# Mixture-of-experts, masked squared-score attention and softmax attention blocks on a token batch

A Trainium2 kernel in raw Bass, and a series of changes to it. Each change is traced through the code, then its result is given.

The kernel keeps the token matrix `x` in SBUF and passes it through mixture, attention and `hla_block` stages, each with its own layer norm and its own engine programs ordered by counting semaphores. `hla_block` makes `NC` = 4 trips of 512 tokens, and each trip handles `HP` = 8 head pairs in `UN` = 16 turns `u`. The tensor engine projects q, k and v into `PS` banks 0 and 1, forms scores in banks 2 and 3, squares the masked scores into banks 4 and 5 and applies them to `V` in banks 6 and 7. The scalar engine empties the projections into `qT`, `kT`, `qkhi` and `V` and makes `Ahi`, while the vector engine masks and computes the remainders `qklo` and `Alo`. Buffers `qT`, `kT`, `qkhi`, `qklo`, `Am`, `Ahi`, `Alo` and `Wm` have two slots each, and waits on `s_evac`, `s_qklo`, `s_A`, `s_Am`, `s_Alo`, `s_W`, `s_Wm` and `s_O` guard their filling and reuse.

## The inputs

The reference program's inputs, by name, type and shape:

~~~text
L0_attn_x: float32 [8, 256, 128]
L0_attn_W_q: float32 [128, 1024]
L0_attn_W_k: float32 [128, 1024]
L0_attn_W_v: float32 [128, 1024]
L0_attn_W_o: float32 [1024, 128]
L0_ffn_Wr: float32 [128, 8]
L0_ffn_norm_w: float32 [8, 128]
L0_ffn_Wg: float32 [8, 128, 256]
L0_ffn_Wu: float32 [8, 128, 256]
L0_ffn_Wd: float32 [8, 256, 128]
L0_ffn_f_norm: float32 [128]
L0_ffn_fWg: float32 [128, 64]
L0_ffn_fWu: float32 [128, 64]
L0_ffn_fWd: float32 [64, 128]
L1_attn_W_q: float32 [128, 128]
L1_attn_W_k: float32 [128, 128]
L1_attn_W_v: float32 [128, 128]
L1_attn_W_o: float32 [128, 128]
L1_ffn_gate_w: float32 [128, 8]
L1_ffn_gate_b: float32 [8]
L1_ffn_sh_w1: float32 [128, 512]
L1_ffn_sh_b1: float32 [512]
L1_ffn_sh_w2: float32 [512, 128]
L1_ffn_sh_b2: float32 [128]
L1_ffn_ew1: float32 [8, 128, 512]
L1_ffn_eb1: float32 [8, 512]
L1_ffn_ew2: float32 [8, 512, 128]
L1_ffn_eb2: float32 [8, 128]
~~~

## The kernel

This version passes the check below. Parts that the changes do not touch are left out, as marked.

~~~python
from contextlib import ExitStack
import concourse.bass as bass
from concourse import mybir
F32 = mybir.dt.float32
F32R = mybir.dt.float32r
BF16 = mybir.dt.bfloat16
ALU = mybir.AluOpType
ACT = mybir.ActivationFunctionType
AX = mybir.AxisListType
P = 128
NB, T = 8, 256
NT = NB * T // P
TOK = NB * T
W512 = 512
NC = TOK // W512
NE = 8
SEQ = NE + 1
CAP = 512
NM = 4
MISC = 8
LN_EPS = 1e-5
RMS_EPS = 1e-6
def layer_norm(nc, g, sb, sem, mixture, split=True):
# ... lines 24 to 37 left out
    def pool_part(pool):
        pool.memset(eps_ln[:], LN_EPS).then_inc(s_eps, 1)
        pool.memset(eps_rms[:], RMS_EPS).then_inc(s_eps, 1)
    def act_part(act):
# ... lines 42 to 48 left out
        for k in range(NC):
            cols = slice(k * W512, (k + 1) * W512)
            act.wait_ge(s_tr, k + 1)
            act.activation(g["xT"][:, cols], PS[:, k, :], ACT.Copy).then_inc(s_xT, 1)
            if split:
                act.activation(g["xhi"][:, cols], PS[:, k, :], ACT.Copy).then_inc(s_xT, 1)
    def dve_part(dve):
        n = [0]
        def then(ins):
            n[0] += 1
            ins.then_inc(s_ln, 1)
            dve.wait_ge(s_ln, n[0])
# ... lines 61 to 64 left out
        dve.tensor_tensor(m2[:], st[:, :, 2], st[:, :, 5], ALU.add)
        then(dve.tensor_tensor(diff[:], st[:, :, 1], st[:, :, 4], ALU.subtract))
        then(dve.tensor_tensor(diff[:], diff[:], diff[:], ALU.mult))
        then(dve.scalar_tensor_tensor(out=m2[:], in0=diff[:], scalar=P / 4.0, in1=m2[:],
# ... lines 69 to 81 left out
        def low(k):
            cols = slice(k * W512, (k + 1) * W512)
            dve.wait_ge(s_xT, 2 * (k + 1))
            dve.tensor_tensor(g["xlo"][:, cols], g["xT"][:, cols], g["xhi"][:, cols].bitcast(F32),
                              ALU.subtract).then_inc(s_xlo, 1)
        for t in range(NT):
            dve.tensor_scalar(xr[:, t, :], x[:, t, :], mean[:, t:t + 1], row_scale[:, t:t + 1],
                              ALU.subtract, ALU.mult).then_inc(s_xr, 1)
            if split and t % 4 == 3 and t > 8:
                low(t // 4 - 2)
# ... lines 92 to 94 left out
    def pe_part(pe):
        for t in range(NT):
            pe.wait_ge(s_xr, t + 1)
            ins = pe.transpose(PS[:, t // 4, (t % 4) * P:(t % 4 + 1) * P], xr[:, t, :], g["ident"][:])
            if t % 4 == 3:
                ins.then_inc(s_tr, 1)
    return pool_part, act_part, dve_part, pe_part, rms, s_xT, s_xlo
def mixture_block(nc, g, tag, kind, weights):
    x, xr, PS = g["x"], g["xr"], g["PS"]
    A = kind == "A"
    NF = 2 if A else 4
    NF0 = 1 if A else 4
    QF = 2 if A else 1
    UP = NM * P
    WC = UP + NF * P + MISC
    LAST = SEQ - 1
    with ExitStack() as c:
        def sb(name, shape, dt=F32):
            return c.enter_context(nc.sbuf_tensor(f"{tag}_{name}", shape, dt))
        def sem(name):
            return g["sem"](f"{tag}_{name}")
        pool_norm, act_norm, dve_norm, pe_norm, rms, s_xT, s_xlo = layer_norm(nc, g, sb, sem, kind)
        lg, ex, pr, top, sel, rank = (sb(n, [P, NT, NE]) for n in ("lg", "ex", "pr", "top", "sel", "rank"))
        mx, sm, rs = (sb(n, [P, NT]) for n in ("mx", "sm", "rs"))
# ... lines 119 to 129 left out
        wrow = [sb(f"wrow{i}", [P, TOK]) for i in range(3)]
        gate = [sb(f"gate{i}", [P, NF, W512]) for i in range(2)] if A else None
        hid = [sb(f"hid{i}", [P, NF, W512]) for i in range(2)]
        hhi = [sb(f"hhi{i}", [P, NF, W512], F32R) for i in range(2)]
        hlo = [sb(f"hlo{i}", [P, NF, W512], F32R) for i in range(2)]
        part = [sb(f"part{i}", [P, W512]) for i in range(2)]
        acc = sb("acc", [P, TOK])
        kept = sb("kept", [P, TOK])
# ... lines 138 to 165 left out
        SPLIT = 6 if A else 5
        n_first, n_second = (1, 2) if A else (2, 1)
        block = c.enter_context(nc.Block())
        def banks(n):
            return QF * feats(n)
        def feats(n):
            return 0 if isinstance(n, int) and n == 0 else NC * NF0 + (n - 1) * (NC * NF)
        def low(engine, n, k):
# ... lines 174 to 177 left out
            for m in range(nf):
                engine.wait_ge(s_hhi if A else s_gelu, feats(n) + nf * k + m + 1)
                engine.tensor_tensor(hlo[k % 2][:, m, :], hid[k % 2][:, m, :], hhi[k % 2][:, m, :].bitcast(F32),
                                     ALU.subtract).then_inc(s_lo, 1)
        @block.sync
        def _(sp):
            def load(n, i):
                sp.dma_start(raw[i][:], weights[bass.ds(n, 1)].rearrange("a p c -> (a p) c")).then_inc(s_raw[i], 16)
            load(0, 0)
            load(1, 1)
            with sp.Fori(2, LAST, 2) as n:
                sp.wait_ge(s_down, 4 * n - 4)
                load(n, 0)
                sp.wait_ge(s_down, 4 * n)
                load(n + 1, 1)
            sp.wait_ge(s_down, 4 * LAST - 4)
            load(LAST, 0)
        @block.gpsimd
        def _(pool):
            one = g["ones"][:, 0:1]
            def split(n, i, reused):
                at = n * SPLIT
                pool.wait_ge(s_raw[i], 8 * n + (16 if i == 0 else 8))
                if reused:
# ... lines 202 to 214 left out
                pool.tensor_tensor(dnhi[i][:], dn, one.to_broadcast([P, NF * P]), ALU.mult).then_inc(s_split, 1)
                pool.wait_ge(s_split, at + SPLIT - 2)
                pool.tensor_tensor(uplo[i][:], src, uphi[i][:].bitcast(F32), ALU.subtract).then_inc(s_split, 1)
                pool.tensor_tensor(dnlo[i][:], dn, dnhi[i][:].bitcast(F32), ALU.subtract).then_inc(s_split, 1)
                if A:
                    pool.wait_ge(s_split, at + SPLIT - 1)
            def weigh_acc(k, cols):
                pool.wait_ge(s_part, 4 + k + 1)
                pool.wait_ge(s_rowc, k + 1)
                pool.tensor_tensor(acc[:, cols], acc[:, cols], wrow[1][:, cols], ALU.mult).then_inc(s_comb, 1)
# ... lines 225 to 235 left out
            def add_bias(k, cols):
                pool.wait_ge(s_rowc, 8 + k + 1)
                pool.wait_ge(s_acc, 4 + k)
                pool.tensor_tensor(acc[:, cols], acc[:, cols], wrow[2][:, cols], ALU.add).then_inc(s_comb, 1)
            def add_rows(k, cols):
                tiles = slice(4 * k, 4 * k + 4)
                by = (g["fscale"][:, tiles].unsqueeze(2) if A else half[:].unsqueeze(2)).to_broadcast([P, 4, P])
                pool.tensor_tensor(xr[:, tiles, :], xr[:, tiles, :], by, ALU.mult).then_inc(s_skip, 1)
                pool.wait_ge(s_skip, 2 * k + 1)
                pool.tensor_tensor(x[:, tiles, :], x[:, tiles, :], xr[:, tiles, :], ALU.add).then_inc(s_skip, 1)
            first_extra, second_extra = (weigh_acc, add_kept) if A else (add_kept, add_bias)
            def add(n, extra=None, count=0):
                for k in range(NC):
                    cols = slice(k * W512, (k + 1) * W512)
                    if extra:
                        extra(k, cols)
# ... lines 252 to 278 left out
        def _(pe):
            def group(k):
                return slice(k * W512, (k + 1) * W512)
            def up(n, i, k):
                nf = NF0 if isinstance(n, int) and n == 0 else NF
                if k == 0:
                    pe.wait_ge(s_split, n * SPLIT + SPLIT)
                if isinstance(n, int) and n == 0:
                    pe.wait_ge(s_xlo, k + 1)
                for m in range(QF * nf):
                    q = QF * nf * k + m
# ... lines 290 to 301 left out
            def down(n, i, k):
# ... lines 303 to 312 left out
                ins.then_inc(s_down, 1)
            def rows(at, which, reuse):
                for k in range(NC):
                    if reuse or k >= 2:
                        pe.wait_ge(s_rowc, at + k - 1)
                    pe.matmul(PS[:, 2 + k % 2, :], which[:], g["wT"][:, group(k)], start=True, stop=True).then_inc(s_row, 1)
            def one_pass(n, i):
                up(n, i, 0)
                down(n - 1, 1 - i, NC - 1)
                rows(4 * n, pick[i], True)
                for k in range(1, NC):
                    up(n, i, k)
                    down(n, i, k - 1)
# ... lines 326 to 387 left out
        def _(act):
            def copy_rows(at, i, reuse=False):
                if reuse:
                    act.wait_ge(s_part, at - 4)
                    if i == 1:
                        act.wait_ge(s_comb, 4 * n_first)
                for k in range(NC):
                    act.wait_ge(s_row, at + k + 1)
                    act.activation(wrow[i][:, k * W512:(k + 1) * W512], PS[:, 2 + k % 2, :], ACT.Copy).then_inc(s_rowc, 1)
            def step(n, i, k):
                first = isinstance(n, int) and n == 0
# ... lines 399 to 415 left out
                if A:
                    if not (first and k < 2):
                        act.wait_ge(s_down, 4 * n + k - 1)
                    for m in range(nf):
                        act.wait_ge(s_gu, feats(n) + nf * k + m + 1)
                        act.activation(hhi[k % 2][:, m, :], hid[k % 2][:, m, :], ACT.Copy).then_inc(s_hhi, 1)
            def one_pass(n, i):
                step(n, i, 0)
                copy_rows(4 * n, i, True)
                for k in range(1, NC):
                    step(n, i, k)
# ... lines 427 to 433 left out
            for k in range(NC):
                act.wait_ge(s_wtr, k + 1)
                act.activation(g["wT"][:, k * W512:(k + 1) * W512], PS[0:32, 2 + k % 2, :], ACT.Copy).then_inc(s_wT, 1)
            step(2, 0, 0)
            copy_rows(0, 1)
# ... lines 439 to 449 left out
        def _(dve):
            n_rt = [0]
            def then(ins):
                n_rt[0] += 1
                ins.then_inc(s_rt, 1)
                dve.wait_ge(s_rt, n_rt[0])
            def over(a):
                return a.unsqueeze(2).to_broadcast([P, NT, NE])
            def route_logits():
# ... lines 459 to 465 left out
                then(dve.tensor_reduce(mx[:], lg[:], AX.X, ALU.max))
                dve.tensor_tensor(lg[:], lg[:], over(mx[:]), ALU.subtract).then_inc(s_lmax, 1)
            def route_softmax():
                dve.wait_ge(s_ex, 1)
                then(dve.tensor_reduce(sm[:], ex[:], AX.X, ALU.add))
                then(dve.reciprocal(rs[:], sm[:]))
                then(dve.tensor_tensor(pr[:], ex[:], over(rs[:]), ALU.mult))
# ... lines 473 to 486 left out
            def route_chosen():
                dve.wait_ge(s_sel, 1)
                then(dve.tensor_tensor(pr[:], pr[:], sel[:], ALU.mult))
                then(dve.tensor_reduce(sm[:], pr[:], AX.X, ALU.add))
            def route_places():
# ... lines 492 to 495 left out
                then(dve.tensor_copy(tot[:], PS[:, 3, NT * NE:2 * NT * NE].rearrange("p (t e) -> p t e", e=NE)))
                then(dve.tensor_tensor(rank[:], cum, tot[:], ALU.subtract))
                a, b = tot, tmp
                step = 1
# ... lines 500 to 505 left out
            def route_weights():
# ... lines 507 to 522 left out
                dve.tensor_copy(wpack[:, :, 0:16], whi[:].bitcast(F32))
                dve.tensor_tensor(wpack[:, :, 16:32], wfull[:], whi[:].bitcast(F32), ALU.subtract).then_inc(s_wp, 1)
            def hidden(n, k):
                first = isinstance(n, int) and n == 0
                nf = NF0 if first else NF
                if A:
                    for m in range(nf):
                        at = feats(n) + nf * k + m
                        q = 2 * (nf * k + m) + 1
                        dve.wait_ge(s_gelu, at + 1)
                        dve.wait_ge(s_ring, banks(n) + q + 1)
                        dve.tensor_tensor(hid[k % 2][:, m, :], gate[k % 2][:, m, :], PS[:, 4 + q % 4, :],
                                          ALU.mult).then_inc(s_gu, 1)
            def weigh(n, i, k):
                cols = slice(k * W512, (k + 1) * W512)
                zero, one = (isinstance(n, int) and n == m for m in (0, 1))
                dve.wait_ge(s_down, 4 * n + k + 1)
# ... lines 540 to 547 left out
            def one_pass(n, i):
                for k in range(NC):
                    hidden(n, k)
                    low(dve, n, k)
                    if k:
                        weigh(n, i, k - 1)
                    else:
                        weigh(n - 1, 1 - i, NC - 1)
# ... lines 556 to 572 left out
            early(0, 3)
            route_top(1)
            early(1, 0)
            route_chosen()
            early(1, 1)
            route_places()
            early(1, 2)
            route_weights()
            early(1, 3)
            one_pass(2, 0)
            with dve.Fori(3, LAST - 1, 2) as n:
                one_pass(n, 1)
                one_pass(n + 1, 0)
            one_pass(LAST - 1, 1)
            one_pass(LAST, 0)
            weigh(LAST, 0, NC - 1)
            for k in range(NC):
                tiles = slice(4 * k, 4 * k + 4)
                dve.wait_ge(s_back, k + 1)
                got = PS[:, 4 + k, :].rearrange("p (t d) -> p t d", t=4)
                dve.scalar_tensor_tensor(out=x[:, tiles, :], in0=got, scalar=0.5, in1=x[:, tiles, :],
                                         op0=ALU.mult, op1=ALU.add).then_inc(s_fin, 1)
def hla_block(nc, g, tag, W):
    x, PS = g["x"], g["PS"]
    HP = 8
    UN = 2 * HP
    DK = 64
    BLK = 3 * P
    with ExitStack() as c:
        def sb(name, shape, dt=F32):
            return c.enter_context(nc.sbuf_tensor(f"{tag}_{name}", shape, dt))
        def sem(name):
            return g["sem"](f"{tag}_{name}")
        pool_norm, act_norm, dve_norm, pe_norm, _, s_xT, s_xlo = layer_norm(nc, g, sb, sem, None)
        w = {n: sb("w" + n, [P, HP * P]) for n in "qkv"}
        whi = {n: sb("whi" + n, [P, HP * P], F32R) for n in "qkv"}
        wlo = {n: sb("wlo" + n, [P, HP * P], F32R) for n in "qkv"}
        wo = sb("wo", [P, HP, P])
        xbhi, xblo = sb("xbhi", [P, W512], F32R), sb("xblo", [P, W512], F32R)
        V = sb("V", [P, 4, HP * P])
        qT = [sb(f"qT{i}", [P, W512]) for i in range(2)]
        kT = [sb(f"kT{i}", [P, W512]) for i in range(2)]
        qkhi = [sb(f"qkhi{i}", [P, 2, W512], F32R) for i in range(2)]
        qklo = [sb(f"qklo{i}", [P, 2, W512], F32R) for i in range(2)]
        Am = [sb(f"Am{i}", [P, 2, BLK]) for i in range(2)]
        Ahi = [sb(f"Ahi{i}", [P, 2, T], F32R) for i in range(2)]
        Alo = [sb(f"Alo{i}", [P, 2, T], F32R) for i in range(2)]
        Wm = [sb(f"Wm{i}", [P, 2, BLK]) for i in range(2)]
        OT = sb("OT", [P, HP, W512])
        s_w = {n: sem("s_w" + n) for n in "qkvo"}
        s_whi = sem("s_whi")
        s_wlo = sem("s_wlo")
        s_xb = sem("s_xb")
        s_proj = sem("s_proj")
        s_evac = sem("s_evac")
        s_qklo = sem("s_qklo")
        s_Ahi = sem("s_Ahi")
        s_Alo = sem("s_Alo")
        s_A = sem("s_A")
        s_Am = sem("s_Am")
        s_W = sem("s_W")
        s_Wm = sem("s_Wm")
        s_O = sem("s_O")
        s_OT = sem("s_OT")
        s_res = sem("s_res")
        block = c.enter_context(nc.Block())
        @block.sync
        def _(sp):
            for n in "qkv":
                sp.dma_start(w[n][:], W[n]).then_inc(s_w[n], 16)
            sp.dma_start(wo[:], W["o"]).then_inc(s_w["o"], 16)
        @block.gpsimd
        def _(pool):
            pool_norm(pool)
            for i, n in enumerate("qkv"):
                pool.wait_ge(s_w[n], 16)
                pool.tensor_tensor(whi[n][:], w[n][:], g["ones"][:, 0:1].to_broadcast([P, HP * P]),
                                   ALU.mult).then_inc(s_whi, 1)
                pool.wait_ge(s_whi, i + 1)
                pool.tensor_tensor(wlo[n][:], w[n][:], whi[n][:].bitcast(F32), ALU.subtract).then_inc(s_wlo, 1)
        @block.scalar
        def _(act):
            act_norm(act)
            with act.Fori(0, NC) as it:
                def copy(dst, j, bank):
                    act.wait_ge(s_proj, 26 * it + j + 1)
                    act.activation(dst, PS[:, bank, :], ACT.Copy).then_inc(s_evac, 1)
                def copy_qk(h):
                    j = 0 if h == 0 else 8 + 2 * h
                    if h >= 2:
                        act.wait_ge(s_A, 32 * it + 4 * (h - 1))
                    for i, full in ((0, qT), (1, kT)):
                        act.wait_ge(s_proj, 26 * it + j + i + 1)
                        act.activation(qkhi[h % 2][:, i, :], PS[:, i, :], ACT.Copy)
                        act.activation(full[h % 2][:], PS[:, i, :], ACT.Copy).then_inc(s_evac, 1)
                def high_a(u):
                    act.wait_ge(s_Am, 32 * it + 2 * u + 2)
                    if u >= 2:
                        act.wait_ge(s_W, 32 * it + 2 * u - 2)
                    act.activation(Ahi[u % 2][:], Am[u % 2][:, :, 0:T], ACT.Copy).then_inc(s_Ahi, 1)
                def copy_o(h):
                    act.wait_ge(s_O, UN * it + 2 * h + 2)
                    act.activation(OT[:, h, :], PS[:, 6 + h % 2, :], ACT.Copy).then_inc(s_OT, 1)
                copy_qk(0)
                for j in range(8):
                    copy(V[:, j // 2, j % 2 * W512:(j % 2 + 1) * W512], 2 + j, j % 2)
                copy_qk(1)
                high_a(0)
                high_a(1)
                for h in range(HP):
                    if h + 2 < HP:
                        copy_qk(h + 2)
                    if h + 1 < HP:
                        high_a(2 * h + 2)
                        high_a(2 * h + 3)
                    copy_o(h)
        @block.vector
        def _(dve):
            dve_norm(dve)
            dve.wait_ge(s_xlo, NC)
            with dve.Fori(0, NC) as it:
                dve.tensor_copy(xbhi[:], g["xhi"][:, bass.ds(it * W512, W512)]).then_inc(s_xb, 1)
                dve.tensor_copy(xblo[:], g["xlo"][:, bass.ds(it * W512, W512)]).then_inc(s_xb, 1)
                def mask(u, full, done, dst, bank, used):
                    for h in range(2):
                        n = 32 * it + 2 * u + h
                        dve.wait_ge(full, n + 1)
                        if used is not None:
                            dve.wait_ge(*used(h))
                        dve.tensor_tensor(dst[u % 2][:, h, :], PS[:, bank + h, 0:BLK], g["tri"][:],
                                          ALU.mult).then_inc(done, 1)
                def mask_a(u):
                    mask(u, s_A, s_Am, Am, 2, (lambda h: (s_W, 32 * it + 2 * u - 4 + h + 1)) if u >= 2 else None)
                def mask_w(u):
                    mask(u, s_W, s_Wm, Wm, 4, (lambda h: (s_O, UN * it + u - 1)) if u >= 2 else None)
                def low_qk(h):
                    j = 0 if h == 0 else 8 + 2 * h
                    for i, full in ((0, qT), (1, kT)):
                        dve.wait_ge(s_evac, 24 * it + j + i + 1)
                        if h >= 2:
                            dve.wait_ge(s_A, 32 * it + 4 * (h - 1))
                        dve.tensor_tensor(qklo[h % 2][:, i, :], full[h % 2][:], qkhi[h % 2][:, i, :].bitcast(F32),
                                          ALU.subtract).then_inc(s_qklo, 1)
                def low_a(u):
                    dve.wait_ge(s_Ahi, UN * it + u + 1)
                    if u >= 2:
                        dve.wait_ge(s_W, 32 * it + 2 * u - 2)
                    dve.tensor_tensor(Alo[u % 2][:], Am[u % 2][:, :, 0:T], Ahi[u % 2][:].bitcast(F32),
                                      ALU.subtract).then_inc(s_Alo, 1)
                low_qk(0)
                mask_a(0)
                low_a(0)
                low_qk(1)
                for u in range(UN):
                    if u + 1 < UN:
                        mask_a(u + 1)
                        if u % 2 == 0 and 2 <= u // 2 + 1 < HP:
                            low_qk(u // 2 + 1)
                        low_a(u + 1)
                    mask_w(u)
                for j in range(2):
                    dve.wait_ge(s_proj, 26 * it + 24 + j + 1)
                    rows = x[:, bass.ds(it * 4 + 2 * j, 2), :]
                    dve.tensor_tensor(rows, rows, PS[:, j, 0:2 * P].rearrange("p (t d) -> p t d", t=2),
                                      ALU.add).then_inc(s_res, 1)
        @block.tensor
        def _(pe):
            def proj(bank, lhs, rhs):
                (lh, ll), (rh, rl) = lhs, rhs
                pe.matmul(PS[:, bank, :], lh, rh, start=True, stop=False)
                pe.matmul(PS[:, bank, :], lh, rl, start=False, stop=False)
                pe.matmul(PS[:, bank, :], ll, rh, start=False, stop=True).then_inc(s_proj, 1)
            pe_norm(pe)
            pe.wait_ge(s_wlo, 3)
            pe.wait_ge(s_w["o"], 16)
            pe.wait_ge(s_xlo, NC)
            with pe.Fori(0, NC) as it:
                turn = bass.ds(it * W512, W512)
                def proj_qk(h):
                    j = 0 if h == 0 else 8 + 2 * h
                    for i, n in enumerate("qk"):
                        if j + i >= 2:
                            pe.wait_ge(s_evac, 24 * it + j + i - 1)
                        cols = slice(h * P, (h + 1) * P)
                        proj(i, (whi[n][:, cols], wlo[n][:, cols]), (g["xhi"][:, turn], g["xlo"][:, turn]))
                def proj_v(j):
                    rows, cols = slice(j // 2 * P, (j // 2 + 1) * P), slice(j % 2 * W512, (j % 2 + 1) * W512)
                    pe.wait_ge(s_evac, 24 * it + j + 1)
                    proj(j % 2, (xbhi[:, rows], xblo[:, rows]), (whi["v"][:, cols], wlo["v"][:, cols]))
                def scores(u):
                    h, b = divmod(u, 2)
                    pe.wait_ge(s_qklo, 2 * HP * it + 2 * h + 2)
                    for i in range(2):
                        if u:
                            pe.wait_ge(s_Am, 32 * it + 2 * u - 2 + i + 1)
                        d, at = slice(i * DK, (i + 1) * DK), b * T
                        k, q = kT[h % 2][d, :], qT[h % 2][d, :]
                        hi, lo = qkhi[h % 2][d, :, :], qklo[h % 2][d, :, :]
                        for n, (kk, qq) in enumerate(((hi, hi), (hi, lo), (lo, hi))):
                            pe.matmul(PS[:, 2 + i, 0:T], kk[:, 1, at:at + P], qq[:, 0, at:at + T],
                                      start=n == 0, stop=n == 2)
                        pe.matmul(PS[:, 2 + i, T:BLK], k[:, at + P:at + T], q[:, at + P:at + T],
                                  start=True, stop=True).then_inc(s_A, 1)
                def square(u):
                    pe.wait_ge(s_Alo, UN * it + u + 1)
                    for i in range(2):
                        if u:
                            pe.wait_ge(s_Wm, 32 * it + 2 * u - 2 + i + 1)
                        a = Am[u % 2][:, i, :]
                        hi, lo = Ahi[u % 2][:, i, :], Alo[u % 2][:, i, :]
                        for n, (aa, bb) in enumerate(((hi, hi), (hi, lo), (lo, hi))):
                            pe.matmul(PS[:, 4 + i, 0:T], aa[:, 0:P], bb, start=n == 0, stop=n == 2)
                        pe.matmul(PS[:, 4 + i, T:BLK], a[:, P:T], a[:, P:T], start=True, stop=False)
                        pe.matmul(PS[:, 4 + i, T:BLK], a[:, T:BLK], a[:, T:BLK],
                                  start=False, stop=True).then_inc(s_W, 1)
                def output(u):
                    h, b = divmod(u, 2)
                    if u == 0:
                        pe.wait_ge(s_evac, 24 * it + 10)
                    if b == 0 and h >= 2:
                        pe.wait_ge(s_OT, HP * it + h - 1)
                    pe.wait_ge(s_Wm, 32 * it + 2 * u + 2)
                    bank, at = PS[:, 6 + h % 2, :], b * T
                    for j in range(2):
                        for i in range(2):
                            d = slice(i * DK, (i + 1) * DK)
                            v = V[:, 2 * b + j, (2 * h + i) * DK:(2 * h + i + 1) * DK]
                            wm = Wm[u % 2][:, i, :]
                            src = wm[:, 0:T] if j == 0 else wm[:, T:BLK]
                            ins = pe.matmul(bank[d, at + j * P:at + T], v, src, start=(b == 0 and j == 0),
                                            stop=(b == 1 and j == 1), skip_group_check=True)
                    ins.then_inc(s_O, 1)
                pe.wait_ge(s_xb, 2 * it + 2)
                proj_qk(0)
                for j in range(8):
                    proj_v(j)
                scores(0)
                for u in range(UN):
                    if u % 2 == 0 and u // 2 + 1 < HP:
                        proj_qk(u // 2 + 1)
                    if u + 1 < UN:
                        scores(u + 1)
                    square(u)
                    if u:
                        output(u - 1)
                output(UN - 1)
                pe.wait_ge(s_OT, HP * it + HP)
                for j in range(2):
                    for t in range(2):
                        for h in range(HP):
                            rows = slice((2 * j + t) * P, (2 * j + t + 1) * P)
                            ins = pe.matmul(PS[:, j, t * P:(t + 1) * P], OT[:, h, rows], wo[:, h, :],
                                            start=(h == 0), stop=(h == HP - 1))
                    ins.then_inc(s_proj, 1)
def attention_block(nc, g, tag, W, cst):
    x, PS = g["x"], g["PS"]
    G, J = 4, 4
    H, DH = 16, 8
    SCALE = DH ** -0.5
    BLK = 3 * P
    with ExitStack() as c:
        def sb(name, shape, dt=F32):
            return c.enter_context(nc.sbuf_tensor(f"{tag}_{name}", shape, dt))
        def sem(name):
            return g["sem"](f"{tag}_{name}")
# ... lines 838 to 850 left out
        qk = sb("qk", [P, 2, T])
        qkhi, qklo = sb("qkhi", [P, 2, T], F32R), sb("qklo", [P, 2, T], F32R)
        S = [sb(f"S{i}", [P, 2, G, T], F32R) for i in range(2)]
        V = [sb(f"V{i}", [P, 2, H, 32]) for i in range(2)]
# ... lines 855 to 858 left out
        PT = sb("PT", [P, G, J, BLK])
        OT = sb("OT", [P, G, T])
        rden = sb("rden", [P, 2, H])
        at = sb("at", [P, 2, P])
        atT = sb("atT", [P, 2, P])
        s_w = sem("s_w")
        s_set = sem("s_set")
        s_setp = sem("s_setp")
        s_xb = sem("s_xb")
        s_proj = sem("s_proj")
        s_v = sem("s_v")
        s_rot = sem("s_rot")
# ... lines 871 to 888 left out
        SETUP = 8
        block = c.enter_context(nc.Block())
        @block.sync
        def _(sp):
            for dst, src in ((w, W), (cs, cst["cs"]), (spread, cst["spread"]), (unit, cst["unit"]), (maskf, cst["mask"])):
                sp.dma_start(dst[:], src).then_inc(s_w, 16)
        @block.gpsimd
        def _(pool):
            pool_norm(pool)
            for i in range(2):
                pool.memset(V[i][:], 0.0).then_inc(s_setp, 1)
            for i in range(2):
                pool.memset(mT[i][:].bitcast(F32), 0.0).then_inc(s_setp, 1)
        @block.scalar
        def _(act):
            def high(m):
                act.wait_ge(s_rot, 3 * m + 2)
                act.activation(qkhi[:], qk[:], ACT.Copy).then_inc(s_hi, 1)
            def split_values(m, i):
                act.wait_ge(s_proj, 2 * m + 2)
                act.activation(V[i][:, :, :, 0:DH], PS[:, 6, 0:T].rearrange("p (t h d) -> p t h d", t=2, d=DH),
                               ACT.Copy).then_inc(s_v, 1)
            def spread_copies(m, i, bs):
                for b in bs:
                    act.wait_ge(s_spread, 4 * m + b + 1)
                    act.activation(S[i][:, b % 2, b // 2 * 2:b // 2 * 2 + 2, :],
                                   PS[:, 7 - b % 2, :].rearrange("p (g t) -> p g t", g=2), ACT.Copy).then_inc(s_S, 1)
            def maxima(m, i):
                act.wait_ge(s_mtr, m + 1)
                act.activation(mT[i][0:32, P:BLK], PS[0:32, 6, 0:T], ACT.Copy).then_inc(s_mT, 1)
                act.activation(mT[i][0:32, 0:P], PS[0:32, 6, P:T], ACT.Copy).then_inc(s_mT, 1)
            def exps(n, bs):
                for b in bs:
                    act.wait_ge(s_s2, 8 * n + b + 1)
                    if not (isinstance(n, int) and n == 0):
                        act.wait_ge(s_pv, 4 * n - 3 + b // 2)
                    gq, j = b // 2, b % 2 * 2
                    act.activation(PT[:, gq, j:j + 2, :], PS[:, j:j + 2, P:W512], ACT.Exp, scale=SCALE).then_inc(s_p, 1)
            def transposed(t):
                act.wait_ge(s_atr, t + 1)
                act.activation(atT[:], PS[:, 4, 0:T].rearrange("p (t q) -> p t q", t=2), ACT.Copy).then_inc(s_atT, 1)
            def turn(n, i, front=True, tail=True):
                exps(n, (0,))
                if front:
                    high(n + 1)
                exps(n, (1,))
                if front:
                    split_values(n + 1, 1 - i)
                exps(n, (2,))
                if tail:
                    transposed(n - 1)
                if front:
                    spread_copies(n + 1, 1 - i, (0, 1))
                exps(n, (3,))
                if front:
                    spread_copies(n + 1, 1 - i, (2, 3))
                exps(n, (4, 5, 6, 7))
                if front:
                    maxima(n + 1, 1 - i)
            act_norm(act)
            act.wait_ge(s_setp, 4)
            act.wait_ge(s_set, SETUP)
            high(0)
            split_values(0, 0)
            spread_copies(0, 0, range(4))
            maxima(0, 0)
            turn(0, 0, tail=False)
            with act.Fori(0, NB // 2 - 1) as pair_of_turns:
                n = 2 * pair_of_turns + 1
                turn(n, 1)
                turn(n + 1, 0)
            turn(NB - 1, 1, front=False)
            transposed(NB - 1)
        @block.vector
        def _(dve):
            def rows_in_place(m, i):
                dve.tensor_copy(xb[i][:], g["xT"][:, m * T:(m + 1) * T] if isinstance(m, int)
                                else g["xT"][:, bass.ds(m * T, T)]).then_inc(s_xb, 1)
            def rotate(m):
                dve.wait_ge(s_proj, 2 * m + 1)
                both = cs[:].unsqueeze(1).to_broadcast([P, 2, 2 * T])
                dve.tensor_tensor(tq[:], PS[:, 6:8, :], both, ALU.mult).then_inc(s_rot, 1)
                dve.wait_ge(s_rot, 3 * m + 1)
                dve.tensor_tensor(qk[:], tq[:, :, 0:T], tq[:, :, T:2 * T], ALU.add).then_inc(s_rot, 1)
            def rests(m):
                dve.wait_ge(s_hi, m + 1)
                dve.tensor_tensor(qklo[:], qk[:], qkhi[:].bitcast(F32), ALU.subtract).then_inc(s_rot, 1)
            def maxima(m, bs):
                for b in bs:
                    qt, a, j = b % 2, b // 8, b // 2 % 4
                    dve.wait_ge(s_s1, 16 * m + b + 1)
                    K = P * (qt + 1)
                    src = PS[:, 6 + b % 2, :].rearrange("p (g k) -> p g k", g=2)[:, :, 0:K]
                    dst = nmax[:, qt, :].rearrange("p (g j) -> p g j", j=J)[:, 2 * a:2 * a + 2, j]
                    dve.tensor_reduce(dst, src, AX.X, ALU.max, negate=True).then_inc(s_mx, 1)
            def pack(m):
                dve.wait_ge(s_mx, 16 * m + 16)
                dve.tensor_copy(nhi[:], nmax[:]).then_inc(s_mp, 1)
                dve.wait_ge(s_mp, 3 * m + 1)
                dve.tensor_copy(mp[:, :, 0:H], nhi[:].bitcast(F32)).then_inc(s_mp, 1)
                dve.tensor_tensor(mp[:, :, H:2 * H], nmax[:], nhi[:].bitcast(F32), ALU.subtract).then_inc(s_mp, 1)
            def weighted_values(n, b):
                dve.wait_ge(s_pv, 4 * n + 2 * b + 2)
                dve.tensor_copy(OT[:, 2 * b:2 * b + 2, :],
                                PS[:, 4 + b, :].rearrange("p (g t) -> p g t", g=2)).then_inc(s_ot, 1)
            def normalised(t):
                for qt in range(2):
# ... lines 996 to 998 left out
                    dve.wait_ge(s_at, 4 * t + 2 * qt + 1)
                    dve.tensor_tensor(at[:, qt, :].rearrange("p (h d) -> p h d", d=DH), got[:, :, 0:DH],
                                      rden[:, qt, :].unsqueeze(2).to_broadcast([P, H, DH]),
                                      ALU.mult).then_inc(s_at, 1)
            def residual(t):
                dve.wait_ge(s_o, t + 1)
                rows = x[:, bass.ds(2 * t, 2), :]
                dve.tensor_tensor(rows, rows, PS[:, 5, 0:T].rearrange("p (t d) -> p t d", t=2),
                                  ALU.add).then_inc(s_res, 1)
# ... lines 1008 to 1053 left out
        def _(pe):
            def project(m):
                cols = bass.ds(m * T, T)
                for p in (1, 0):
# ... lines 1058 to 1060 left out
                    ins = pe.matmul(PS[:, 6 + p, T:2 * T], wrot[:, p, :], g["xT"][:, cols], start=True, stop=True)
                ins.then_inc(s_proj, 1)
            def project_v(m, i):
                pe.wait_ge(s_xb, m + 1)
                pe.wait_ge(s_rot, 3 * m + 1)
                for t in range(2):
                    ins = pe.matmul(PS[:, 6, t * P:(t + 1) * P], xb[i][:, t * P:(t + 1) * P], w[:, 2, :],
                                    start=True, stop=True)
                ins.then_inc(s_proj, 1)
            def spread_out(m, bs):
                pe.wait_ge(s_rot, 3 * m + 3)
                for b in bs:
# ... lines 1073 to 1076 left out
                    for e in range(2):
                        p, gr = b % 2, b // 2 * 2 + e
                        dst = PS[:, 7 - b % 2, e * T:(e + 1) * T]
                        pe.matmul(dst, spreadr[:, 2 * p, gr, :], qkhi[:, p, :], start=True, stop=False)
                        ins = pe.matmul(dst, spreadr[:, 2 * p + 1, gr, :], qklo[:, p, :], start=False, stop=True)
                    ins.then_inc(s_spread, 1)
            def scores_down(m, i, bs):
# ... lines 1084 to 1098 left out
            def maxima(m):
                pe.wait_ge(s_mp, 3 * m + 3)
                for t in range(2):
                    ins = pe.transpose(PS[0:32, 6, t * P:(t + 1) * P], mp[:, t, :], g["ident"][:])
                ins.then_inc(s_mtr, 1)
            def scores(n, i, b):
                gr = b // 2
                if b == 0:
                    pe.wait_ge(s_mT, 2 * n + 2)
                if not (isinstance(n, int) and n == 0 and b < 2):
                    pe.wait_ge(s_p, 8 * n + b - 1)
                for e in range(2):
                    j = b % 2 * 2 + e
                    pe.matmul(PS[:, j, P:W512], unitr[:, 4 * gr + j, :], mT[i][:], start=True, stop=False,
                              skip_group_check=True)
                    pe.matmul(PS[:, j, P:3 * P], identb[:], maskb[:, 2 * P:4 * P], start=False, stop=False,
                              skip_group_check=True)
                for e in range(2):
                    j = b % 2 * 2 + e
                    r = slice(32 * j, 32 * j + 32)
                    pe.matmul(PS[:, j, 0:T], S[i][r, 1, gr, P:T], S[i][r, 0, gr, :],
                              start=False, stop=True, skip_group_check=True)
                    ins = pe.matmul(PS[:, j, T:2 * T], S[i][r, 1, gr, 0:P], S[i][r, 0, gr, :],
                                    start=False, stop=True, skip_group_check=True)
                ins.then_inc(s_s2, 1)
# ... lines 1124 to 1134 left out
            def token_major(t):
                pe.wait_ge(s_ot, 2 * t + 2)
                for qt in range(2):
                    for gr in range(G):
                        ins = pe.transpose(PS[:, 4 + qt, gr * P:(gr + 1) * P], OT[:, gr, qt * P:(qt + 1) * P],
                                           g["ident"][:])
                    ins.then_inc(s_otr, 1)
            def transposed(t):
                pe.wait_ge(s_at, 4 * t + 4)
                for qt in range(2):
                    ins = pe.transpose(PS[:, 4, qt * P:(qt + 1) * P], at[:, qt, :], g["ident"][:])
                ins.then_inc(s_atr, 1)
            def output(t):
                pe.wait_ge(s_atT, t + 1)
                for qt in range(2):
                    ins = pe.matmul(PS[:, 5, qt * P:(qt + 1) * P], atT[:, qt, :], w[:, 3, :], start=True, stop=True)
                ins.then_inc(s_o, 1)
# ... lines 1152 to 1198 left out
def macaron(nc, a, out, stages=6):
    with ExitStack() as ctx:
        def sb(name, shape, dt=F32):
            return ctx.enter_context(nc.sbuf_tensor(name, shape, dt))
        g = {
# ... lines 1204 to 1206 left out
            "PS": ctx.enter_context(nc.psum_tensor("PS", [P, 8, W512], F32)),
# ... lines 1208 to 1212 left out
        s_in = ctx.enter_context(nc.semaphore("s_in"))
        s_out = ctx.enter_context(nc.semaphore("s_out"))
        tokens = "(t p) d -> p t d"
        held = []
        def sem(name):
            held.append(nc.alloc_semaphore(name))
            return held[-1]
# ... lines 1220 to 1222 left out
            def _(sp):
                sp.dma_start(g["x"][:], a["x"].rearrange(tokens, p=P)).then_inc(s_in, 16)
                for name in small:
                    sp.dma_start(g[name][:], a[name]).then_inc(s_in, 16)
                sp.wait_ge(s_in, 16 * (len(small) + 1))
        def mixture(kind, tag):
            mixture_block(nc, g, tag, kind, a["mix" + kind])
        def hla():
            hla_block(nc, g, "h", {n: a["hla_w" + n] for n in "qkvo"})
        def attention():
            attention_block(nc, g, "a", a["att_w"], {"cs": a["cs"], "spread": a["spread"], "unit": a["unit"], "mask": a["mask"]})
# ... lines 1234 to 1245 left out
            def _(sp):
                sp.dma_start(out.rearrange(tokens, p=P), g["x"][:]).then_inc(s_out, 16)
                sp.wait_ge(s_out, 16)
def _constants():
# ... lines 1250 to 1252 left out
    H, DH = 16, 8
# ... lines 1254 to 1256 left out
    later = np.where(i[:, None] < i[None, :], off, f(0))
    laterT = later.T.copy()
    j = np.arange(NE)
    c = {
        "ident": np.eye(P, dtype=f), "strict": (i[:, None] < i[None, :]).astype(f), "ones": one,
        "tri": np.concatenate([le, one, le], 1),
        "order": np.tile((NE - j).astype(f)[None], (P, 1)),
# ... lines 1264 to 1269 left out
    spread = np.zeros((P, 4, 4, P), f)
    for part, terms in enumerate(((0, 1), (2, 3), (0, 2), (1, 3))):
        for gr in range(4):
            for jj in range(4):
# ... lines 1274 to 1283 left out
def _layout(inputs):
# ... lines 1285 to 1294 left out
    FA = v["L0_ffn_Wg"].shape[2]
# ... lines 1296 to 1326 left out
def kernel(**inputs):
# ... lines 1328 to 1333 left out
    args = {k[3:]: nc.dram_tensor(k, z.shape, _mybir.dt.from_np(z.dtype), kind="ExternalInput").ap()
            for k, z in arrays.items()}
    out = nc.dram_tensor("out", (TOK, P), _mybir.dt.float32, kind="ExternalOutput").ap()
# ... lines 1337 to 1340 left out
~~~

## The check

Each version is built for the chip and then run in the instruction-level simulator with its race detector on. The run must end, and the outputs must be finite and agree with the reference within bounds. A version can fail by a data race (a PSUM bank conflict among them), a semaphore race, a deadlock, NaN or inf, wrong values, a read of memory that it has not written, or a refusal by the build. The simulator fills memory that was never written with NaN and refuses most reads of bytes that still belong to an earlier tile.

## Change 1, to the kernel above

~~~diff
--- before.py
+++ after.py
@@ -761,7 +761,7 @@
                     proj(j % 2, (xbhi[:, rows], xblo[:, rows]), (whi["v"][:, cols], wlo["v"][:, cols]))
                 def scores(u):
                     h, b = divmod(u, 2)
-                    pe.wait_ge(s_qklo, 2 * HP * it + 2 * h + 2)
+                    pe.wait_ge(s_evac, 24 * it + (2 if h == 0 else 10 + 2 * h))
                     for i in range(2):
                         if u:
                             pe.wait_ge(s_Am, 32 * it + 2 * u - 2 + i + 1)
~~~

In `scores`, the tensor engine's wait on `s_qklo` is replaced by a wait on `s_evac`, with a count that depends on `h`, and the matmuls stay as they were. Two things are to be checked: whether the `s_evac` count implies that `qT`, `kT` and `qkhi` of pair `h` are written, and whether both halves of `qklo[h % 2]` are written before the matmuls of `scores` read them.

`copy_qk(h)` counts two copies on `s_evac`. With `j` equal to 0 or `8 + 2 * h`, the `kT` copy brings the count to 24 * it + 2 or 24 * it + 10 + 2 * h, which are the values in the new wait. The `qT` copy is one count earlier, and each `qkhi` copy stands before its counted copy in a queue that the Trainium skill's page "PSUM — Partial Sum Buffer" calls strict FIFO. All three buffers are therefore written.

`qklo[h % 2]` is written by the vector engine in `low_qk(h)`, whose two subtractions wait for the same `s_evac` counts and then increment `s_qklo`. In trip 0, the new wait of `scores(0)` asks for `s_evac` >= 2, which is already met because `proj_v(7)` waited for 8. The subtractions start on counts 1 and 2 of the same semaphore, and the `s_evac` count awaited here does not tell that they have finished. The tensor engine's last news from the vector engine is `s_xb` >= 2, which precedes `low_qk(0)`, and `if u:` skips the `s_Am` wait at `u` = 0.

The first matmul reads only `hi`. The second pairs `hi` with `lo` and reads half 0 of `qklo[0]`, whose write no wait orders before it.

Verdict: it fails with a data race.

Result: the version failed with a data race.

~~~text
RaceCondition: Single-core race (core 0)
READ(h_qklo0) without proper synchronization with prior op WRITE(h_qklo0) which is DVE instruction #306, but this READ is only synchronized with DVE instructions through #305.
Prior Instruction I-2756 : DVE TensorTensor wait:S[h_s_evac]>=R[DVE_tmp_2753] out=[dt.float32r@h_qklo0_set:[[1024, 128], [1, 512]]] in=[dt.float32@h_qT0_set:[[512, 128], [1, 512]], dt.float32@h_qkhi0_set:[[1024, 128], [1, 512]]] op=AluOpType.subtract  update:S[h_s_qklo]++1
Current Instruction I-3300 :  PE Matmult out=[dt.float32@PS_set+1024:[[4096, 128], [1, 256]]] in=[dt.float32r@h_qklo0_set:[[1024, 64], [1, 256]], dt.float32r@h_qkhi0_set+512:[[1024, 64], [1, 128]]] start_tensor_calc=False stop_tensor_calc=False tile_size=(64, 128) tile_position=(0, 0) 
~~~

## Change 2, to the kernel above

~~~diff
--- before.py
+++ after.py
@@ -625,6 +625,7 @@
         s_xb = sem("s_xb")
         s_proj = sem("s_proj")
         s_evac = sem("s_evac")
+        s_qkhi = sem("s_qkhi")
         s_qklo = sem("s_qklo")
         s_Ahi = sem("s_Ahi")
         s_Alo = sem("s_Alo")
@@ -661,10 +662,10 @@
                     j = 0 if h == 0 else 8 + 2 * h
                     if h >= 2:
                         act.wait_ge(s_A, 32 * it + 4 * (h - 1))
-                    for i, full in ((0, qT), (1, kT)):
-                        act.wait_ge(s_proj, 26 * it + j + i + 1)
-                        act.activation(qkhi[h % 2][:, i, :], PS[:, i, :], ACT.Copy)
-                        act.activation(full[h % 2][:], PS[:, i, :], ACT.Copy).then_inc(s_evac, 1)
+                    copy(qT[h % 2][:], j, 0)
+                    act.activation(qkhi[h % 2][:, 0, :], PS[:, 0, :], ACT.Copy).then_inc(s_qkhi, 1)
+                    copy(kT[h % 2][:], j + 1, 1)
+                    act.activation(qkhi[h % 2][:, 1, :], PS[:, 1, :], ACT.Copy).then_inc(s_qkhi, 1)
                 def high_a(u):
                     act.wait_ge(s_Am, 32 * it + 2 * u + 2)
                     if u >= 2:
@@ -677,14 +678,11 @@
                 for j in range(8):
                     copy(V[:, j // 2, j % 2 * W512:(j % 2 + 1) * W512], 2 + j, j % 2)
                 copy_qk(1)
-                high_a(0)
-                high_a(1)
                 for h in range(HP):
+                    high_a(2 * h)
+                    high_a(2 * h + 1)
                     if h + 2 < HP:
                         copy_qk(h + 2)
-                    if h + 1 < HP:
-                        high_a(2 * h + 2)
-                        high_a(2 * h + 3)
                     copy_o(h)
         @block.vector
         def _(dve):
@@ -706,9 +704,8 @@
                 def mask_w(u):
                     mask(u, s_W, s_Wm, Wm, 4, (lambda h: (s_O, UN * it + u - 1)) if u >= 2 else None)
                 def low_qk(h):
-                    j = 0 if h == 0 else 8 + 2 * h
                     for i, full in ((0, qT), (1, kT)):
-                        dve.wait_ge(s_evac, 24 * it + j + i + 1)
+                        dve.wait_ge(s_qkhi, 2 * HP * it + 2 * h + i + 1)
                         if h >= 2:
                             dve.wait_ge(s_A, 32 * it + 4 * (h - 1))
                         dve.tensor_tensor(qklo[h % 2][:, i, :], full[h % 2][:], qkhi[h % 2][:, i, :].bitcast(F32),
~~~

The change copies `qT` and `kT` ahead of `qkhi`, signals `qkhi` on a new `s_qkhi` that `low_qk` awaits, and moves the `high_a` calls to the head of each `h` turn. Two things are to be checked: whether `PS` banks 0 and 1 are rewritten only after the `qkhi` copies have read them, and whether `high_a`, `copy_o`, `square` and `output` can always proceed in the new order.

In the new `copy_qk(0)`, `copy(qT[h % 2][:], j, 0)` raises `s_evac` to 1, and the next scalar instruction reads `PS[:, 0, :]` again for `qkhi`, counted on `s_qkhi`. `proj_v(0)` waits only for `s_evac` >= 24 * it + 1 and then writes bank 0 with `start=True`. The tensor engine never waits on `s_qkhi`, so this write can meet the `qkhi` read of the same bank and partitions. The Trainium skill's page "PSUM — Partial Sum Buffer" says that the hardware does not arbitrate such a pair. `proj_v(1)` has the same gap on bank 1 at `s_evac` >= 24 * it + 2.

The new scalar order also closes a circle. `copy_o(0)` waits for `s_O` >= 2, the increment of `output(1)`. That stands behind `square(2)`, which waits for `s_Alo` >= 3. `low_a(2)` waits for `s_Ahi` >= 3, and `high_a(2)` is queued behind `copy_o(0)`. The counts stop at `s_O` = 1, `s_Alo` = 2 and `s_Ahi` = 2.

The bank conflict is met first: `proj_v(0)` precedes `scores(0)`, while the circle closes at `u` = 2.

Verdict: it fails with a data race.

Result: the version failed with a data race.

~~~text
PsumBankConflict: PSUM bank conflict (core 0): PE WRITE(PS) and the earlier Activation READ(PS) both use PSUM bank 0, partitions 0-31, and nothing orders them: the earlier instruction is Activation instruction #200 and engine PE is only synchronized with Activation instructions through #199. Two engines may not access one 2048-byte PSUM bank within the same 32-partition quadrant at the same time, reads included and whether or not their bytes overlap (here partitions 0-127 on Activation and 0-127 on PE): the bank is one single-ported RAM per partition and the hardware does not arbitrate. On trn2 the NEFF runs to completion and NRT reports TRAINIUM_NC_ERROR_TYPE_PSUM_COLLISION (NRT_EXEC_COMPLETED_WITH_ERR, code 1004), a colliding read can return corrupted data and a colliding Activation or DVE write is mostly dropped; measured for every pairing of a PE write, an Activation read or write and a DVE read or write in one block, clean across quadrants and across banks. Order the two with a semaphore wait, or put them on different banks. (neuron-cc's scheduler fences such pairs, in a pass concourse does not run; Tile serializes the accesses to each PSUM bank.)
[cut]
~~~

## Change 3, to the kernel above

~~~diff
--- before.py
+++ after.py
@@ -625,6 +625,7 @@
         s_xb = sem("s_xb")
         s_proj = sem("s_proj")
         s_evac = sem("s_evac")
+        s_qkhi = sem("s_qkhi")
         s_qklo = sem("s_qklo")
         s_Ahi = sem("s_Ahi")
         s_Alo = sem("s_Alo")
@@ -661,10 +662,10 @@
                     j = 0 if h == 0 else 8 + 2 * h
                     if h >= 2:
                         act.wait_ge(s_A, 32 * it + 4 * (h - 1))
-                    for i, full in ((0, qT), (1, kT)):
-                        act.wait_ge(s_proj, 26 * it + j + i + 1)
-                        act.activation(qkhi[h % 2][:, i, :], PS[:, i, :], ACT.Copy)
-                        act.activation(full[h % 2][:], PS[:, i, :], ACT.Copy).then_inc(s_evac, 1)
+                    copy(qT[h % 2][:], j, 0)
+                    act.activation(qkhi[h % 2][:, 0, :], PS[:, 0, :], ACT.Copy).then_inc(s_qkhi, 1)
+                    copy(kT[h % 2][:], j + 1, 1)
+                    act.activation(qkhi[h % 2][:, 1, :], PS[:, 1, :], ACT.Copy).then_inc(s_qkhi, 1)
                 def high_a(u):
                     act.wait_ge(s_Am, 32 * it + 2 * u + 2)
                     if u >= 2:
@@ -677,14 +678,11 @@
                 for j in range(8):
                     copy(V[:, j // 2, j % 2 * W512:(j % 2 + 1) * W512], 2 + j, j % 2)
                 copy_qk(1)
-                high_a(0)
-                high_a(1)
                 for h in range(HP):
+                    high_a(2 * h)
+                    high_a(2 * h + 1)
                     if h + 2 < HP:
                         copy_qk(h + 2)
-                    if h + 1 < HP:
-                        high_a(2 * h + 2)
-                        high_a(2 * h + 3)
                     copy_o(h)
         @block.vector
         def _(dve):
~~~

The change copies `qT` and `kT` before `qkhi`, adds `s_qkhi` increments, and moves the `high_a` calls to the head of each `h` turn, leaving `low_qk` unchanged. Two things are to be checked: whether each `s_evac` wait in `low_qk`, `proj_qk` and `proj_v` implies that the `qkhi` copy concerned has finished, and whether `copy_o(h)` can complete before `high_a(2 * h + 2)` is issued.

`copy` now puts the `s_evac` increment on the `qT` or `kT` copy, and the `qkhi` copy of that half comes after it with an increment of `s_qkhi`, which no engine awaits. `low_qk(0)` at `i` = 0 waits for `s_evac` >= 1 and then reads `qT[0]` and half 0 of `qkhi[0]`. At that count the `qT` copy is finished and the `qkhi` copy is only next in the scalar queue, so the subtraction can read half 0 before it is written.

The same count lets `proj_v(0)` overwrite bank 0 while that `qkhi` copy reads it, and `proj_v(1)` has this gap on bank 1 at `s_evac` >= 2. The vector engine has only this wait between the `xblo` copy and its read, whereas the tensor engine also has the three bank 1 matmuls of `proj_qk(0)` to run, so the read of `qkhi[0]` can be met first.

`copy_o(0)` waits for `s_O` >= 2 from `output(1)`, behind `square(2)`, which needs `s_Alo` >= 3. `low_a(2)` needs `s_Ahi` >= 3 from `high_a(2)`, queued behind `copy_o(0)`. That circle cannot open, but it is reached only at `u` = 2.

Verdict: it fails with a data race.

Result: the version failed with a data race.

~~~text
RaceCondition: Single-core race (core 0)
READ(h_qkhi0) without proper synchronization with prior op WRITE(h_qkhi0) which is Activation instruction #200, but this READ is only synchronized with Activation instructions through #199.
Prior Instruction I-2448 : ACT Activation out=[dt.float32r@h_qkhi0_set:[[1024, 128], [1, 512]]] in=[dt.float32@PS_set:[[4096, 128], [1, 512]], 0, 1, 0] func=ActivationFunctionType.Copy  update:S[h_s_qkhi]++1
Current Instruction I-2756 : DVE TensorTensor wait:S[h_s_evac]>=R[DVE_tmp_2753] out=[dt.float32r@h_qklo0_set:[[1024, 128], [1, 512]]] in=[dt.float32@h_qT0_set:[[512, 128], [1, 512]], dt.float32@h_qkhi0_set:[[1024, 128], [1, 512]]] op=AluOpType.subtract  update:S[h_s_qklo]++1
~~~

## Change 4, to the kernel above

~~~diff
--- before.py
+++ after.py
@@ -761,16 +761,13 @@
                     proj(j % 2, (xbhi[:, rows], xblo[:, rows]), (whi["v"][:, cols], wlo["v"][:, cols]))
                 def scores(u):
                     h, b = divmod(u, 2)
-                    pe.wait_ge(s_qklo, 2 * HP * it + 2 * h + 2)
+                    pe.wait_ge(s_evac, 24 * it + (2 if h == 0 else 10 + 2 * h))
                     for i in range(2):
                         if u:
                             pe.wait_ge(s_Am, 32 * it + 2 * u - 2 + i + 1)
                         d, at = slice(i * DK, (i + 1) * DK), b * T
                         k, q = kT[h % 2][d, :], qT[h % 2][d, :]
-                        hi, lo = qkhi[h % 2][d, :, :], qklo[h % 2][d, :, :]
-                        for n, (kk, qq) in enumerate(((hi, hi), (hi, lo), (lo, hi))):
-                            pe.matmul(PS[:, 2 + i, 0:T], kk[:, 1, at:at + P], qq[:, 0, at:at + T],
-                                      start=n == 0, stop=n == 2)
+                        pe.matmul(PS[:, 2 + i, 0:T], k[:, at:at + P], q[:, at:at + T], start=True, stop=True)
                         pe.matmul(PS[:, 2 + i, T:BLK], k[:, at + P:at + T], q[:, at + P:at + T],
                                   start=True, stop=True).then_inc(s_A, 1)
                 def square(u):
~~~

In `scores`, one matmul on `kT` and `qT` replaces the three on `qkhi` and `qklo`, and the wait moves from `s_qklo` to `s_evac`. Two things are to be checked: whether the `s_evac` count implies that `qT` and `kT` of pair `h` are written, and whether `low_qk` has finished reading `qT`, `kT` and `qkhi` before `copy_qk` overwrites them.

Each trip adds 24 to `s_evac`: two for pair 0, eight for `V` and two for each later pair. The `kT` copy of pair `h` is number 2 for `h` = 0 and number 10 + 2 * h otherwise, with `qT` one earlier. The new wait names exactly these counts, so both operands are written. No matmul reads `qkhi` or `qklo` any more.

`copy_qk(h)` for `h` >= 2 refills the slot of pair `h - 2` after `s_A` >= 32 * it + 4 * (h - 1), which includes `scores(2h - 3)`. Those matmuls waited for both `s_Am` increments of `mask_a(2h - 4)`, and the vector program places `low_qk(h - 2)` before that mask. For `h` = 2 the chain is `low_qk(0)`, `mask_a(0)`, `scores(1)`, `s_A` = 4. The Trainium skill's page "PSUM — Partial Sum Buffer" gives VectorE a strict FIFO queue and has matmuls complete in program order, so the reads are over.

In the next trip `copy_qk(0)` and `copy_qk(1)` follow projections issued after `s_xb` >= 2 * it + 2, which the vector engine reaches only after its last `low_qk`.

Verdict: it passes the check.

Result: the version passed the check.

## Change 5, on top of change 4

~~~diff
--- before.py
+++ after.py
@@ -612,11 +612,7 @@
         V = sb("V", [P, 4, HP * P])
         qT = [sb(f"qT{i}", [P, W512]) for i in range(2)]
         kT = [sb(f"kT{i}", [P, W512]) for i in range(2)]
-        qkhi = [sb(f"qkhi{i}", [P, 2, W512], F32R) for i in range(2)]
-        qklo = [sb(f"qklo{i}", [P, 2, W512], F32R) for i in range(2)]
         Am = [sb(f"Am{i}", [P, 2, BLK]) for i in range(2)]
-        Ahi = [sb(f"Ahi{i}", [P, 2, T], F32R) for i in range(2)]
-        Alo = [sb(f"Alo{i}", [P, 2, T], F32R) for i in range(2)]
         Wm = [sb(f"Wm{i}", [P, 2, BLK]) for i in range(2)]
         OT = sb("OT", [P, HP, W512])
         s_w = {n: sem("s_w" + n) for n in "qkvo"}
@@ -625,9 +621,6 @@
         s_xb = sem("s_xb")
         s_proj = sem("s_proj")
         s_evac = sem("s_evac")
-        s_qklo = sem("s_qklo")
-        s_Ahi = sem("s_Ahi")
-        s_Alo = sem("s_Alo")
         s_A = sem("s_A")
         s_Am = sem("s_Am")
         s_W = sem("s_W")
@@ -661,15 +654,8 @@
                     j = 0 if h == 0 else 8 + 2 * h
                     if h >= 2:
                         act.wait_ge(s_A, 32 * it + 4 * (h - 1))
-                    for i, full in ((0, qT), (1, kT)):
-                        act.wait_ge(s_proj, 26 * it + j + i + 1)
-                        act.activation(qkhi[h % 2][:, i, :], PS[:, i, :], ACT.Copy)
-                        act.activation(full[h % 2][:], PS[:, i, :], ACT.Copy).then_inc(s_evac, 1)
-                def high_a(u):
-                    act.wait_ge(s_Am, 32 * it + 2 * u + 2)
-                    if u >= 2:
-                        act.wait_ge(s_W, 32 * it + 2 * u - 2)
-                    act.activation(Ahi[u % 2][:], Am[u % 2][:, :, 0:T], ACT.Copy).then_inc(s_Ahi, 1)
+                    copy(qT[h % 2][:], j, 0)
+                    copy(kT[h % 2][:], j + 1, 1)
                 def copy_o(h):
                     act.wait_ge(s_O, UN * it + 2 * h + 2)
                     act.activation(OT[:, h, :], PS[:, 6 + h % 2, :], ACT.Copy).then_inc(s_OT, 1)
@@ -677,14 +663,9 @@
                 for j in range(8):
                     copy(V[:, j // 2, j % 2 * W512:(j % 2 + 1) * W512], 2 + j, j % 2)
                 copy_qk(1)
-                high_a(0)
-                high_a(1)
                 for h in range(HP):
                     if h + 2 < HP:
                         copy_qk(h + 2)
-                    if h + 1 < HP:
-                        high_a(2 * h + 2)
-                        high_a(2 * h + 3)
                     copy_o(h)
         @block.vector
         def _(dve):
@@ -705,30 +686,10 @@
                     mask(u, s_A, s_Am, Am, 2, (lambda h: (s_W, 32 * it + 2 * u - 4 + h + 1)) if u >= 2 else None)
                 def mask_w(u):
                     mask(u, s_W, s_Wm, Wm, 4, (lambda h: (s_O, UN * it + u - 1)) if u >= 2 else None)
-                def low_qk(h):
-                    j = 0 if h == 0 else 8 + 2 * h
-                    for i, full in ((0, qT), (1, kT)):
-                        dve.wait_ge(s_evac, 24 * it + j + i + 1)
-                        if h >= 2:
-                            dve.wait_ge(s_A, 32 * it + 4 * (h - 1))
-                        dve.tensor_tensor(qklo[h % 2][:, i, :], full[h % 2][:], qkhi[h % 2][:, i, :].bitcast(F32),
-                                          ALU.subtract).then_inc(s_qklo, 1)
-                def low_a(u):
-                    dve.wait_ge(s_Ahi, UN * it + u + 1)
-                    if u >= 2:
-                        dve.wait_ge(s_W, 32 * it + 2 * u - 2)
-                    dve.tensor_tensor(Alo[u % 2][:], Am[u % 2][:, :, 0:T], Ahi[u % 2][:].bitcast(F32),
-                                      ALU.subtract).then_inc(s_Alo, 1)
-                low_qk(0)
                 mask_a(0)
-                low_a(0)
-                low_qk(1)
                 for u in range(UN):
                     if u + 1 < UN:
                         mask_a(u + 1)
-                        if u % 2 == 0 and 2 <= u // 2 + 1 < HP:
-                            low_qk(u // 2 + 1)
-                        low_a(u + 1)
                     mask_w(u)
                 for j in range(2):
                     dve.wait_ge(s_proj, 26 * it + 24 + j + 1)
@@ -743,9 +704,9 @@
                 pe.matmul(PS[:, bank, :], lh, rl, start=False, stop=False)
                 pe.matmul(PS[:, bank, :], ll, rh, start=False, stop=True).then_inc(s_proj, 1)
             pe_norm(pe)
-            pe.wait_ge(s_wlo, 3)
+            pe.wait_ge(s_wlo, 2)
+            pe.wait_ge(s_xlo, 2)
             pe.wait_ge(s_w["o"], 16)
-            pe.wait_ge(s_xlo, NC)
             with pe.Fori(0, NC) as it:
                 turn = bass.ds(it * W512, W512)
                 def proj_qk(h):
@@ -771,14 +732,12 @@
                         pe.matmul(PS[:, 2 + i, T:BLK], k[:, at + P:at + T], q[:, at + P:at + T],
                                   start=True, stop=True).then_inc(s_A, 1)
                 def square(u):
-                    pe.wait_ge(s_Alo, UN * it + u + 1)
                     for i in range(2):
+                        pe.wait_ge(s_Am, 32 * it + 2 * u + i + 1)
                         if u:
                             pe.wait_ge(s_Wm, 32 * it + 2 * u - 2 + i + 1)
                         a = Am[u % 2][:, i, :]
-                        hi, lo = Ahi[u % 2][:, i, :], Alo[u % 2][:, i, :]
-                        for n, (aa, bb) in enumerate(((hi, hi), (hi, lo), (lo, hi))):
-                            pe.matmul(PS[:, 4 + i, 0:T], aa[:, 0:P], bb, start=n == 0, stop=n == 2)
+                        pe.matmul(PS[:, 4 + i, 0:T], a[:, 0:P], a[:, 0:T], start=True, stop=True)
                         pe.matmul(PS[:, 4 + i, T:BLK], a[:, P:T], a[:, P:T], start=True, stop=False)
                         pe.matmul(PS[:, 4 + i, T:BLK], a[:, T:BLK], a[:, T:BLK],
                                   start=False, stop=True).then_inc(s_W, 1)
~~~

The change removes the high and low parts of `qT`, `kT` and `Am`, makes `square` read `Am` after `s_Am`, and lowers the tensor engine's opening waits on `s_wlo` and `s_xlo` to 2. Two things are to be checked: whether all of `xhi` and `xlo` is written before `proj_qk` reads it, and whether `whi["v"]` and `wlo["v"]` are written before `proj_v` reads them.

`low(k)` subtracts `xhi` from `xT` after `s_xT` >= 2 * (k + 1), so each `s_xlo` increment stands for a finished chunk of both `xhi` and `xlo`. The tensor engine's own wait now covers 2 of the `NC` = 4 chunks. Before `proj_qk(0)`, however, it also waits for `s_xb` >= 2 * it + 2, and the vector engine increments `s_xb` only after `dve.wait_ge(s_xlo, NC)`. All four chunks are therefore written before the first projection.

The Pool walks `enumerate("qkv")` and writes `whi[n]` and then `wlo[n]`, with one `s_wlo` increment per letter. A count of 2 covers q and k, which is enough for `proj_qk(0)`. The writes of `whi["v"]` and `wlo["v"]` belong to the third step.

`proj_v(0)` adds only `s_evac` >= 1, a scalar engine count, and `s_w["o"]` counts a load. `s_whi` is awaited by the Pool alone. Nothing that the tensor engine has awaited follows the Pool's third step, so its first matmul can read `whi["v"]` while the Pool is still writing it.

Verdict: it fails with a data race.

Result: the version failed with a data race.

~~~text
RaceCondition: Single-core race (core 0)
READ(h_whiv) without proper synchronization with prior op WRITE(h_whiv) which is Pool instruction #124, but this READ is only synchronized with Pool instructions through #123.
Prior Instruction I-2416 :  PL TensorTensor wait:S[h_s_wv]>=16 out=[dt.float32r@h_whiv_set:[[1024, 128], [1, 1024]]] in=[dt.float32@h_wv_set:[[1024, 128], [1, 1024]], dt.float32@ones_set:[[128, 128], [0, 1024]]] op=AluOpType.mult  update:S[h_s_whi]++1
Current Instruction I-3043 :  PE Matmult wait:S[h_s_evac]>=R[PE_tmp_3040] out=[dt.float32@PS_set:[[4096, 128], [1, 512]]] in=[dt.float32r@h_whiv_set:[[1024, 128], [1, 512]], dt.float32r@h_xbhi_set:[[512, 128], [1, 128]]] start_tensor_calc=True stop_tensor_calc=False tile_size=(128, 128) tile_position=(0, 0) 
~~~
